# A change to a kernel

A Trainium2 kernel in raw Bass. Each change is traced through the code before it is run; then its result is given, and at the end why.

## The inputs

From the reference program:

~~~python
kernel_name = 'mk_macaron_d1_jaxref_r8_3e8491'
~~~

The reference program's inputs, by name, type and shape:

~~~text
L0_attn_x: float32 [8, 256, 256]
L0_attn_wq_idx: float32 [256, 2048]
L0_attn_wk_idx: float32 [256, 128]
L0_attn_w_iw: float32 [256, 16]
L0_attn_wq: float32 [256, 2048]
L0_attn_wk: float32 [256, 128]
L0_attn_wv: float32 [256, 128]
L0_attn_wo: float32 [2048, 256]
L0_ffn_gate_w: float32 [256, 8]
L0_ffn_w_gate: float32 [8, 256, 176]
L0_ffn_w_up: float32 [8, 256, 176]
L0_ffn_w_down: float32 [8, 176, 256]
L0_ffn_sw_gate: float32 [256, 352]
L0_ffn_sw_up: float32 [256, 352]
L0_ffn_sw_down: float32 [352, 256]
~~~

## The kernel

This version passes the check below. Parts that the changes do not touch are left out, as marked.

~~~python
import numpy as np
import concourse.bass as bass
import concourse.mybir as mybir
from collections import Counter
from contextlib import ExitStack
T = 2048
D = 256
DW = D + 2
NG = 4
GT = 512
NH = 16
NE = 8
HE = 176
NT = 39
NX = 7
BLOCK = 2432
PLACES = ([4608 + BLOCK * e for e in range(8)], [0, 2432, 4864, 8192, 10624, 13056, 16384, 18816])
ROOM = 2176
SPARE = NE * ROOM
CLEAR = 9
CLEARS = -(-(SPARE // 128 + 1) // CLEAR)
WHOLE = -(-(T - NE * 127) // 128)
BATCHES = (((0, 1), (2, 3)), ((0, 1), (2,), (3,)))
NEG = -1e30
MARK = -3e38
SCALE = float(128) ** -0.5
EPS = 1e-5
TILES = [(b, h, 384 * b + 128 * h, 128 * (h + 1)) for b in range(2) for h in range(2)]
APART = ((0, 0, 0), (1, 0, 0), (1, 0, 1))
def order():
    def bring(*names):
        return [("bring", q) for q in names]
    def split(eh, el, *names):
        return [("split", q, eh, el) for q in names]
    def high(*names):
        return [("hi", q, "act") for q in names]
    def low(*names):
        return [("lo", q, "dve") for q in names]
    def lifts(*names):
        return [("lift", q) for q in names if q[3]]
    def centre(key, g, at, *engines):
        k = 4 // len(engines)
        return [("centre", key, g, at, eng, k * i, k) for i, eng in enumerate(engines)]
    def part(n, q):
        return ("ex", n, q // 2, q % 2)
    def scatters(n, *groups):
        return [st for r in range(2) for g in groups for st in
                [("tag", n, g)] * r + [("scatter", n, i, r) for i in range(4 * g, 4 * g + 4)]]
    def marks(n, *groups):
        return [("mark", n, g, 0) for g in groups]
    def spread(n, g, r):
        return [("scatter", n, i, r) for i in range(4 * g, 4 * g + 4)]
    def shared(n, groups, fills, begun=0, between=lambda s, behind: ()):
        tasks = [(g, i) for g in groups for i in range(3)]
        for s in range(len(tasks) + 2):
            if s < len(tasks):
                if s >= begun:
                    yield ("gu", n, *tasks[s])
            yield from between(s, "gu")
            if s < len(tasks):
                yield ("tm", n, *tasks[s])
            yield from between(s, "tm")
            if 1 <= s <= len(tasks):
                yield ("gl", n, *tasks[s - 1])
            if s < len(tasks):
                yield ("gh", n, *tasks[s])
            yield from fills(s, 0)
            if s >= 2:
                yield ("down", n, *tasks[s - 2])
                if tasks[s - 2][1] == 2:
                    yield ("deposit", n, tasks[s - 2][0])
            yield from fills(s, 1)
    def sparse(n, fills):
        for j in range(NT + 2):
# ... lines 75 to 84 left out
            yield from fills(j)
    def prefetch(n):
        return [("fetch", n, j) for j in range(NX - 1)]
    parts = [part(0, 2 * x_ + p) for p in range(2) for x_ in range(NE)]
    def part_of(what, *ks):
        return [(what, 0, (0, 1, 3)[k // 3], k % 3) for k in ks]
    yield from [("load", q) for q in ("x0", "x1", "gw", "ident", "iw")]
# ... lines 92 to 97 left out
    yield from [("logits", 0, 0, 1), ("blank", 0), ("zfill", 0)] + high(("sh", 0, 2)) + [("logits", 0, 1, 3)]
    yield from low(("sh", 0, 1), ("sh", 0, 2)) + [("gu", 0, 0, 0), ("stats", "m0", 12, 2, 12), ("means", 2)]
    yield from [("unturn", 0, 0, 1), ("unturn", 0, 1, 1), ("untwist", 0, 0, 1), ("pick", 0, 0), ("gv", 0, 0, 0)]
    yield from part_of("gu", 1) + part_of("tm", 0) + [("sel", 0, 0), ("shift", 0, 0)] + part_of("gu", 2) + [("squares", 2)]
    yield from part_of("tm", 1) + [("raise", 0, 0), ("stats", "m0", 14, 2, 14)]
    yield from [("count", 0, 0, 6), ("place", 0, 0, 6), ("choose", 0, 0)] + marks(0, 0, 1) + scatters(0, 0, 1)
    yield from [("root", 1, 8, 8)] + part_of("down", 0) + part_of("gu", 3) + [("moments", "m0", 8, 8, 8)]
    yield from part_of("tm", 2) + centre("m0", 3, 12, "dve", "act") + centre("m0", 2, 8, "dve", "act")
    yield from part_of("down", 1) + [("flip", "m0", 3, 6, 7)] + part_of("tm", 3) + high(parts[0])
    yield from [("flip", "m0", 2, 6, 7), ("logits", 0, 3, 1)] + low(parts[0]) + high(parts[1])
    yield from part_of("down", 2) + [("deposit", 0, 0), ("logits", 0, 2, 3)] + high(parts[2])
    yield from [("unturn", 0, 3, 6), ("unturn", 0, 2, 6), ("untwist", 0, 1, 6)]
    yield from high(parts[3]) + part_of("gu", 4) + [("pick", 0, 1)] + part_of("down", 3) + [("sel", 0, 1), ("shift", 0, 1)]
    yield from part_of("tm", 4) + [("raise", 0, 1), ("count", 0, 1, 6), ("place", 0, 1, 6), ("choose", 0, 1)] + marks(0, 2, 3)
    yield from spread(0, 2, 0) + spread(0, 3, 0) + [("tag", 0, 2)] + spread(0, 2, 1) + [("index", 0, 0), ("index", 0, 1)]
    yield from [("tag", 0, 3)] + spread(0, 3, 1) + high(*parts[4:6]) + part_of("gu", 5) + [("tables", 0), ("tail", 0)]
    yield from part_of("tm", 5) + part_of("down", 4) + high(*parts[6:9]) + low(*parts[1:3]) + part_of("gu", 6) + [("offs", 0, 7)]
    yield from low(parts[3]) + part_of("tm", 6) + part_of("down", 5) + [("deposit", 0, 1)] + high(*parts[9:12]) + low(parts[4])
    yield from part_of("gu", 7) + low(*parts[5:7]) + part_of("tm", 7) + part_of("down", 6) + high(*parts[12:16])
    yield from low(*parts[7:9]) + part_of("gu", 8) + low(*parts[9:11]) + lifts(*parts[8:10]) + part_of("tm", 8)
# ... lines 118 to 121 left out
        late = [("sm", 0), ("wqi", 4), ("wqi", 5), ("wqi", 6)]
# ... lines 123 to 154 left out
    yield from centre("a", 0, 0, "dve", "act") + [("gain", 0, 1, 0)]
    def fill3(s, late):
        if (s, late) == (0, 0):
            yield from bring(("wqi", 7))
# ... lines 159 to 168 left out
    yield from (st for st in shared(0, [2], fill3, 2) if st != ("tm", 0, 2, 0))
# ... lines 170 to 173 left out
    def halve(h):
        for name, (_, when) in coming.items():
            if h == when:
                yield from split("act", "dve", name)
        for name, (when, _) in coming.items():
            if h == when:
                yield from bring(name)
# ... lines 181 to 202 left out
    def begin_topk(g):
        left.extend((what, g, b, r) for b in range(2) for what, r in [("best", r) for r in range(4)] + [("mask", 0)])
        return [("causal", g, 0), ("causal", g, 1)]
    def drip(k):
        out = left[:k]
        del left[:k]
        return out
    nextq = [0]
    def ahead_to(U):
        while nextq[0] <= min(U, 63):
            yield ("q", nextq[0])
            nextq[0] += 1
# ... lines 215 to 232 left out
        stats = lambda g, i: [("stats", "m1", 4 * g + 2 * i, 2, 4 * g + 2 * i)]
# ... lines 234 to 291 left out
        elif U in (4, 6):
# ... lines 293 to 338 left out
            if k < len(pieces):
                yield from bring(pieces[k])
        if U in (8, 9):
            yield from centre("a", 3, 12, "act", "act")[U - 8:U - 7]
        if u in (11, 12) and g < 2:
            yield from centre("q", g + 1, 4 * g + 4, "act", "act")[u - 11:u - 10]
        if u == 13 and g < 2:
            yield from begin_topk(g + 2)
        yield from third
    yield from [("gu", 1, 0, 0), ("wo", 61), ("pv", 62), ("flip_p", 63), ("gv", 1, 0, 0), ("wo", 62), ("pv", 63)]
    yield from [("gu", 1, 0, 1), ("wo", 63), ("gv", 1, 0, 1)]
    yield ("second",)
    yield from [("refill", x) for x in range(3, NE)] + [st for st in later if st]
    norm3 = centre("m1", 3, 12, "dve", "act")
    def between4(s, behind):
        if (s, behind) == (0, "gu"):
            yield from [(p, "m1", 12, 4, 12) for p in ("stats", "rough", "moments")] + norm3[:1]
        elif (s, behind) == (0, "tm"):
            yield from norm3[1:]
        elif (s, behind) == (1, "tm"):
            yield ("flip", "m1", 3, 6, 7)
        elif (s, behind) == (3, "gu"):
            yield from [("shift", 1, 2), ("raise", 1, 2), ("count", 1, 2, 7), ("place", 1, 2, 7), ("choose", 1, 2)] + marks(1, 3)
            yield from scatters(1, 3)
    def fill4(s, late):
        if (s, late) == (2, 0):
            yield from [("logits", 1, 3, 6), ("pick", 1, 2), ("sel", 1, 2)]
        elif (s, late) == (4, 0):
            yield ("tables", 1)
        elif (s, late) == (6, 0):
            yield ("offs", 1, 6)
        elif (s, late) == (9, 1):
            yield from prefetch(1) + [("turn_x", 1, 0), ("index", 1, 0)]
        elif (s, late) == (10, 1):
            yield from [("turn_x", 1, 1), ("index", 1, 1)]
    yield from shared(1, [0, 1, 2], fill4, 2, between4)
    def fill5(j):
        if j in (25, 26, 28, 29, 35, 36):
            yield ("read", 1, *divmod((25, 26, 28, 29, 35, 36).index(j), 2))
        elif j == 38:
            yield ("gu", 1, 3, 0)
        elif j == 39:
            yield from [("store", 0, 0), ("tm", 1, 3, 0)]
        if 28 <= j < NT:
            yield sums.pop(0)
    sums = [("sum", 1, g, *divmod(i, 4)) for g in range(2) for i in range(8)]
    yield from sparse(1, fill5)
    yield from [("read", 1, 3, 0), ("read", 1, 3, 1)] + sums + [("store", 1, 0), ("sum", 1, 2, 0), ("sum", 1, 2, 1), ("store", 2, 0)]
    def fill6(s, late):
        if (s, late) == (4, 0):
            yield from [("sum", 1, 3, 0), ("sum", 1, 3, 1)]
    yield from (st for st in shared(1, [3], fill6, 1) if st != ("tm", 1, 3, 0))
    yield from [("store", 3, 0), ("store", 3, 1)]
def buffer(key, g):
    return {"m0": (0, 1, 2, 3), "a": (1, 1, 1, 1), "q": (4, 4, 4, 4), "m1": (1, 5, 0, 6)}[key][g]
def slot(key, g):
    return {"m0": (0, 2, 1, 3), "a": (0, 1, 1, 1), "q": (0, 0, 0, 1), "m1": (4, 5, 0, 1)}[key][g]
def turned(which, g):
    return "q" if which and g in (1, 2) else "a"
def task(st):
    n, g, i = st[1:4]
    return 3 * ((0, 1, 3, 2), (0, 1, 2, 3))[n][g] + i
# ... lines 401 to 461 left out
    def __init__(self, e):
        self.e, self.had = e, {}
    def wait_ge(self, sem, value):
        if value > self.had.get(sem.name, 0):
            self.e.wait_ge(sem, value)
            self.had[sem.name] = value
def macaron_kernel(nc, x, cst_in, row_in, gw_in, wsh_in, wex_in, wqi_in, ws_in, wiw_in, wq_in, wo_in, out):
# ... lines 469 to 473 left out
    ALU = mybir.AluOpType
    ACT = mybir.ActivationFunctionType
    AX = mybir.AxisListType
# ... lines 477 to 479 left out
    with ctx:
        def sb(name, shape, dt=f32, stack=ctx):
            return stack.enter_context(nc.sbuf_tensor(name, shape, dt))
        def dram(name, shape, dt=f32):
            return nc.dram_tensor(name, shape, dt, kind="Internal").ap()
        def carve(arena, o, shape):
            v = arena[:, o:o + int(np.prod(shape))]
            if len(shape) == 2:
                v = v.rearrange("p (a b) -> p a b", b=shape[1])
            elif len(shape) == 3:
                v = v.rearrange("p (a b c) -> p a b c", b=shape[1], c=shape[2])
            return v
        def f(ap):
            return ap.bitcast(f32)
        X = sb("X", [128, 16, D])
        with ExitStack() as fs:
            XN23 = sb("XN23", [128, 2, 4, DW], f32, fs)
        with ExitStack() as fs:
            RAW = sb("RAW", [128, 31232], f32, fs)
        RT = sb("RT", [128, 7168], f32r)
        RR = sb("RR", [128, 24064], f32r)
        R1 = RR[:, 0:21504]
        RAWT, RAWR = RAW[:, 0:7168], RAW[:, 7168:31232]
# ... lines 503 to 509 left out
        SEL = sb("SEL", [128, 16, NE], bf16)
        TOT = sb("TOT", [128, 4, NE], bf16)
        XI = sb("XI", [128, 2, 16], u32)
        IDX = sb("IDX", [128, 8], u32)
        TAGS = sb("TAGS", [128, 2, 16, 2])
# ... lines 515 to 517 left out
        PA = sb("PA", [128, 2816])
        ROW = sb("ROW", [128, 120])
# ... lines 520 to 522 left out
        PS = [ctx.enter_context(nc.psum_tensor(f"ps{i}", [128, 512], f32)) for i in range(8)]
        XG = [dram(f"xg{n}", [SPARE + 128, DW]) for n in range(2)]
        YR = [dram(f"yr{n}", [2 * T + 128 * NT, D]) for n in range(2)]
        KEPT = dram("kept", [NE, 128, BLOCK])
        XN = carve(PA, 0, (4, DW))
# ... lines 528 to 536 left out
        OFF, ROWS, CNTR = (PA[0:1, b + 40 * k:b + 40 * k + num].bitcast(i32) for k, num in enumerate((NT, NT, NE)))
        EPSC = PA[:, b + 88:b + 89]
        assert b + 89 <= 2816
        LG, O1, O2, EX, MS, T1, T2, m1, m2, k1, m1x, ts8, CUT, OC, CF, NUM, BE, IB, BS, gw, wiw, upper = small.values()
# ... lines 541 to 543 left out
        class Work:
            def __init__(self, FA, RA):
                F = lambda o, *shape: carve(FA, o, shape)
                self.YS = F(5 * DW, 4, D)
                o = 5 * DW + 4 * D
                self.SM, self.TM = F(o, 2, GT), F(o + 1024, 2, GT)
                self.S, self.G = F(o, 2, 176), F(o + 352, 2, 256)
                self.XS = [F(DW * k + (o + 864 - 5 * DW if k > 4 else 0), DW) for k in range(NX)]
                self.GH, self.GL = carve(RA, 0, (3, GT)), carve(RA, 1536, (3, GT))
                self.XTH, self.XTL = carve(RA, 0, (3, D)), carve(RA, 768, (3, D))
                self.GTH, self.GTL = carve(RA, 1536, (2, D)), carve(RA, 2048, (2, D))
        with ExitStack() as fs:
            M0 = Work(sb("FA1", [128, 4362], f32, fs), sb("RA1", [128, 3072], f32r, fs))
        with ExitStack() as fs:
            A = lambda name, shape, dt=f32: sb(name, shape, dt, fs)
            SP = A("SP", [128, 2, 2, 384])
            W = [PA[:, 2048:2816], A("W", [128, 768])]
            PTH = R1[:, 16384:17152].rearrange("p (h n) -> p h n", h=2)
            PTL = R1[:, 17152:17920].rearrange("p (h n) -> p h n", h=2)
            OH, OL = R1[:, 17920:18432], R1[:, 18432:18944]
            QIH = R1[:, 18944:19200].rearrange("p (b n) -> p b n", b=2)
            QIL = R1[:, 19200:19456].rearrange("p (b n) -> p b n", b=2)
            QH = R1[:, 19456:20480].rearrange("p (r b n) -> p r b n", r=4, b=2)
            QL = R1[:, 20480:21504].rearrange("p (r b n) -> p r b n", r=4, b=2)
            QF = A("QF", [128, 4, 2, 128])
            KF = A("KF", [128, 2, 128])
            KH, KL = A("KH", [128, GT], f32r), A("KL", [128, GT], f32r)
            VH, VL = A("VH", [128, 4, 128], f32r), A("VL", [128, 4, 128], f32r)
            M8 = A("M8", [128, 4, 8])
            NB, SM, RC = (A(q, [128, 2, 4]) for q in ("NB", "SM", "RC"))
            R = A("R", [128, 2, 384])
            with ExitStack() as gs:
                KIH, KIL = sb("KIH", [128, GT], f32r, gs), sb("KIL", [128, GT], f32r, gs)
                IW = sb("IW", [128, 4, NH], f32, gs)
            with ExitStack() as gs:
                K2 = sb("K2", [128, 4, DW], f32, gs)
            I, IM = PA[:, 0:768], PA[:, 768:1536]
            KIF, QIF = carve(PA, 1536, (2, 128)), carve(PA, 1792, (2, 128))
        with ExitStack() as fs:
            FA = sb("FA", [128, 4362], f32, fs)
            M1 = Work(FA, sb("RA", [128, 3072], f32r, fs))
        MOE = [M0, M1]
        BLANK = [stage[:].rearrange("p a b -> p (a b)")[:, 512:512 + DW], stage[:, 0, 0:DW]]
        IDLE = stage[:, 1, 2:256].bitcast(bf16)
        LT = [stage[0:2 * NE, 0, 0:GT], stage[0:2 * NE, 1, 256:256 + GT]]
        SHELF = [stage[:, 0, 0:512], stage[:, 1, 256:768]]
        NORMED = [XN, xn, XN23[:, 0], XN23[:, 1], carve(stage[:].rearrange("p a b -> p (a b)"), 0, (4, D)),
                  K2, carve(FA, 0, (4, DW))]
        BACK = [XN[:, :, 0:D], xn[:, :, 0:D]]
        BACK += [carve(a_, o, (4, D)) for a_, o in ((RAWT, 4608), (RAWT, 5632), (RAWR, 21504), (RAWR, 22528),
                                                    (RAWR, 0), (RAWR, 1024))]
        SLOTS = [(xh[:, k], xl[:, k]) for k in range(2)]
# ... lines 596 to 608 left out
        S = {q: ctx.enter_context(nc.semaphore(f"s_{q}")) for q in names}
# ... lines 610 to 636 left out
        def plain_parts(n, g):
            return n == 0 and g != 2
        PLAIN = sum(3 for g in range(NG) if plain_parts(0, g))
        def halves_of(name):
            _, w, dst = weight(name)
            if name[0] in ("sh", "dn") and name[1] == 0:
                cols = slice(0, 512) if name[0] == "sh" else slice(512, 768)
                raw = room(("sh", 0, name[2]), 768)[:, cols]
                return dst[:, 0:768][:, cols], dst[:, 768:1536][:, cols], raw
            return dst[:, 0:w], dst[:, w:2 * w], room(name, w)
        def hi_of(name):
            eng, value = upper_of[name]
            return S["hi_" + eng], value
        def lo_of(name):
            eng, value = stored[name]
            return S["lo_" + eng], value
        def span(m, q):
            return slice(4 * BATCHES[m][q][0], 4 * BATCHES[m][q][-1] + 4)
        def fetches(n, j):
            k = j % NX
            return n * len(range(k, NT, NX)) + j // NX + 1
        def stores(n, j):
            k = j % 4
            return n * len(range(k, NT, 4)) + j // 4 + 1
        def settled(lane, m, g):
            num = min(8 * BATCHES[m][[g in q for q in BATCHES[m]].index(True)][-1] + 8 + NE - 1, NT)
            for k in range(4):
                lane.wait_ge(S[f"yst{k}"], 16 * (m * len(range(k, NT, 4)) + len(range(k, num, 4))))
        def own(name):
            return name[2] if name[0] in ("sh", "dn") else 3 + 2 * name[2] + name[3]
        def room(name, w):
            if name[0] == "sh":
                o = 1536 * name[2] + 768
                return (RAWR, RAWT)[name[1]][:, o:o + 768]
            if name[0] == "ex":
                _, n, e, p = name
                o = PLACES[n][e] + (1408 if p else 0) + w
                return RAWR[:, o:o + w]
            return SHELF[landed[name][0]][:, 0:w]
        def arrived(name):
            if name[0] in ("sh", "dn", "ex"):
                return S[f"raw{own(name)}"], 16 * (name[1] + 1)
            return S[f"full{landed[name][0]}"], 16 * landed[name][1]
        GU = [st for st in stages if st[0] == "gu"]
        UP = [("gv", *st[1:]) if st[1:] in APART else st for st in GU]
        TURNS = {}
# ... lines 683 to 685 left out
        LOGITS = {st[1:3]: st for st in stages if st[0] == "logits" and st[1] == 1}
        LOGITS.update({(0, g): st for st in stages if st[0] == "untwist" for g in BATCHES[0][st[2]]})
        WIDE = {st[2]: st for st in stages if st[0] == "logits" and st[1] == 0}
        LAST = [[st for st in stages if st[0] == "count" and st[1] == m][-1] for m in range(2)]
        OFFS = [st for st in stages if st[0] == "offs"]
        PLACED = {(st[1], g): at[st].get("place", 0) + 1 for st in stages if st[0] == "place" for g in BATCHES[st[1]][st[2]]}
        CENTRED = {}
# ... lines 693 to 695 left out
        MARKED = {st[1:]: at[st].get("mark", 0) + 1 for st in stages if st[0] == "mark"}
        WEIGHED = {(st[1], g): at[st].get("choose", 0) + 1 for st in stages if st[0] == "choose"
                   for g in BATCHES[st[1]][st[2]]}
        def returned(m, g, r):
            return YR[m][T * r + 512 * g:T * r + 512 * g + 512, :].rearrange("(p t) d -> p t d", t=4)
        def drained(st, bank):
            return S[f"bank{bank}"], at[st].get(("bank", bank), 0) + 1
        def tm_done(c):
            if c < 0:
                return S["bank2"], 0
            return drained(UP[c], 2 + c % 2)
        def x_split(key, g):
            return [drained(*turn) for turn in TURNS[key, g]]
        def x_unread(key, g):
            if key == "m0":
                return S["gu"], 0
            if key == "a":
                return (S["gu"], (6, 24)[g]) if g < 2 else (S["qip"], 16 * g)
            if key == "q":
                return S["qp"], 16 * g
            return ((S["qip"], 64), (S["qip"], 64), (S["qp"], 48), (S["qp"], 64))[g]
        @block.tensor
        def _(e):
            t = Lane(e)
            regs = {}
            def three(o, pairs, first=True, last=True):
                seq = [q for lh, ll, rh, rl in pairs for q in ((lh, rh), (lh, rl), (ll, rh))]
                for i, (a, c) in enumerate(seq):
                    ins = e.matmul(o, a, c, start=first and i == 0, stop=last and i == len(seq) - 1,
                                   skip_group_check=True)
                return ins
            def plain(o, a, c, start=True, stop=True):
                return e.matmul(o, a, c, start=start, stop=stop, skip_group_check=True)
            def split_x(w, o, h, key, g):
                H, L = SLOTS[slot(key, g)]
                return [(w[:, o + 128 * dc:o + 128 * dc + 128], w[:, h + o + 128 * dc:h + o + 128 * dc + 128],
                         H[:, dc, :], L[:, dc, :]) for dc in range(2)]
            def narrow(bank, key, g, w, k):
                H, L = SLOTS[slot(key, g)]
                for i in range(4):
                    o, tok = 2 * k * i, slice(128 * i, 128 * i + 128)
                    for dc in range(2):
                        plain(PS[bank][:, o:o + 2 * k], H[:, dc, tok], w[:, dc, :], dc == 0, False)
                        ins = plain(PS[bank][:, o:o + k], L[:, dc, tok], w[:, dc, 0:k], False, dc == 1)
                return ins
            def products(bank, b, F, H, L, KXF, KXH, KXL):
                o, kb = PS[bank], slice(256 * b, 256 * b + 256)
                plain(o[:, 0:128], F[:, b, :], KXF[:, b, :])
                return three(o[:, 128:384], [(H[:, b, :], L[:, b, :], KXH[:, kb], KXL[:, kb])])
            for st in stages:
                kind, a, n = st[0], st[1:], at[st]
                def free(bank):
                    t.wait_ge(S[f"bank{bank}"], n.get(("bank", bank), 0))
                    t.wait_ge(S["xres"], n.get(("emptied", bank), 0))
# ... lines 750 to 765 left out
                elif kind == "logits" and a[0] == 0:
# ... lines 767 to 769 left out
                    H, L = SLOTS[slot("m0", g)]
# ... lines 771 to 792 left out
                elif kind == "count":
                    m, q, bank = a
                    groups = BATCHES[m][q]
                    o, num = 4 * groups[0], 4 * len(groups)
                    t.wait_ge(S["selected"], n.get("count", 0) + 1)
                    t.wait_ge(S["ones"], 1)
                    t.wait_ge(S["upperb"], 1)
# ... lines 800 to 824 left out
                elif kind == "down":
# ... lines 826 to 828 left out
                    GH, GL = MOE[m].GH, MOE[m].GL
                    if plain_parts(m, g):
                        t.wait_ge(*tm_done(n.get("down", 0)))
                    else:
                        t.wait_ge(S["gl"], n.get("down", 0) + 1 - PLAIN)
                        t.wait_ge(*lo_of(("dn", 0, i) if m == 0 else ("sh", 1, i)))
                    for c in range(4):
# ... lines 836 to 845 left out
                        ins = plain(y, GL[:, k3, sl], w[:, 512:768], False, i == 2)
                    ins.then_inc(S["down"], 1)
                elif kind == "turn_x":
                    m, j = a
# ... lines 850 to 856 left out
                elif kind == "hidden":
                    m, j = a
                    t.wait_ge(S["off"], m + 1)
                    regs[m, j] = e.value_load(OFF[0:1, j:j + 1], min_val=0, max_val=max(PLACES[m]))
                    t.wait_ge(*drained(("turn_x", m, j), j % 2))
                    if j == 0 and m == 0:
                        for x_ in range(NE):
# ... lines 864 to 870 left out
                    for dc in range(2):
                        H, L = (v[:, j % 3, 128 * dc:128 * dc + 128] for v in (MOE[m].XTH, MOE[m].XTL))
# ... lines 873 to 885 left out
                elif kind == "sink":
# ... lines 887 to 894 left out
                    H, L = MOE[m].GTH[:, j % 2, :], MOE[m].GTL[:, j % 2, :]
# ... lines 896 to 900 left out
                elif kind == "project":
# ... lines 902 to 907 left out
                    H, L = SLOTS[slot(key, g)]
# ... lines 909 to 947 left out
                elif kind == "l":
# ... lines 949 to 954 left out
                    F, H, L = (QF[:, h % 4], QH[:, h % 4], QL[:, h % 4]) if g < 2 else (QIF, QIH, QIL)
# ... lines 956 to 958 left out
                elif kind == "scores":
                    U = a[0]
# ... lines 961 to 964 left out
                    for i in range(2):
# ... lines 966 to 968 left out
                        free(1 + i)
                        products(1 + i, b, QF[:, h % 4], QH[:, h % 4], QL[:, h % 4], KF, KH, KL).then_inc(S["sc"], 1)
                elif kind == "flip_p":
                    U = a[0]
# ... lines 973 to 980 left out
                elif kind == "pv":
                    U = a[0]
                    g, u = divmod(U, 16)
                    b = u % 2
                    t.wait_ge(S["vl"], 2 * g + 2)
                    t.wait_ge(*drained(("flip_p", U), 3))
                    t.wait_ge(*drained(("flip_p", U), 4))
                    free(5)
                    o2 = PS[5][:, :].rearrange("p (h n) -> p h n", h=2)
                    three(o2[:, :, :], [(VH[:, 2 * b, :], VL[:, 2 * b, :], PTH[:, :, 0:256], PTL[:, :, 0:256])],
                          True, False)
                    three(o2[:, :, 128:256], [(VH[:, 2 * b + 1, :], VL[:, 2 * b + 1, :], PTH[:, :, 256:384],
                                               PTL[:, :, 256:384])], False, True).then_inc(S["ov"], 1)
                elif kind == "wo":
                    U = a[0]
                    g, u = divmod(U, 16)
                    j, b = divmod(u, 2)
                    bank = 6 + b
                    t.wait_ge(*drained(("pv", U), 5))
                    if j == 0:
                        free(bank)
                    for i in range(2):
                        h = 2 * j + i
                        t.wait_ge(*lo_of(("wo", h // 2)))
                        w = weight(("wo", h // 2))[2]
                        wh = w[:, 256 * (h % 2):256 * (h % 2) + 256]
# ... lines 1007 to 1015 left out
        def _(e):
            t = Lane(e)
            def copy(o, i):
                return e.activation(o, i, ACT.Copy)
            for st in stages:
# ... lines 1021 to 1027 left out
                elif kind == "logits" and a[0] == 0:
                    m, g, bank = a
                    t.wait_ge(S["turnable"], n.get("logits", 0) + 1)
                    t.wait_ge(S["gate"], n.get("unturn", 0))
                    copy(LT[g % 2], PS[bank][0:2 * NE, :]).then_inc(S[f"bank{bank}"], 1)
# ... lines 1033 to 1037 left out
                elif kind == "centre" and a[3] == "act":
                    key, g, o, _, from_, num = a
                    t.wait_ge(S["rstd"], n["moments"])
                    t.wait_ge(S["xt"], n.get(("flipped", buffer(key, g)), 0))
                    if key == "a":
                        t.wait_ge(S["sct1"], 128)
                    elif key == "q":
                        t.wait_ge(S["lo_pool"], n[("lo", "pool")])
                        t.wait_ge(S["lo_dve"], n[("lo", "dve")])
                    elif (key, g) == ("m1", 1):
                        t.wait_ge(S["lgp"], 128)
# ... lines 1049 to 1057 left out
                elif kind in ("split", "hi") and a[1] == "act":
# ... lines 1059 to 1066 left out
                    high, _, raw = halves_of(name)
                    copy(high, raw).then_inc(S["hi_act"], 1)
                elif kind == "lift":
                    _, w, dst = weight(a[0])
# ... lines 1071 to 1075 left out
                elif kind == "root":
                    k, o, num = a
                    t.wait_ge(S["var"], n["stats"])
                    t.wait_ge(S["spread"], n.get("squares", 0))
                    e.activation(nt[:, o:o + num, 1], mv[:, o:o + num, 1], ACT.Sqrt, bias=EPSC).then_inc(S["rooted"], 1)
# ... lines 1081 to 1097 left out
                elif kind == "raise":
                    r = span(*a)
                    t.wait_ge(S["shifted"], n.get("raise", 0) + 1)
                    e.activation(EX[:, r, :], EX[:, r, :], ACT.Exp).then_inc(S["expd"], 1)
                    e.activation(m2[:, r], m2[:, r], ACT.Exp).then_inc(S["raised"], 1)
                elif kind == "tm":
                    m, g, i = a
                    s, c = task(st), n.get("tm", 0)
                    t.wait_ge(S["gu"], 2 * c + 1)
                    t.wait_ge(*tm_done(c - 2))
                    t.wait_ge(S["tg"], n.get("turn_g", 0))
                    t.wait_ge(S["idx"], n.get("sink", 0))
                    e.activation(MOE[m].SM[:, s % 2, :], PS[s % 2][:, :], ACT.Silu).then_inc(S[f"bank{s % 2}"], 1)
                elif kind == "gh":
                    m, g, i = a
                    s, c = task(st), n.get("gh", 0) + PLAIN
                    t.wait_ge(*tm_done(c))
                    t.wait_ge(S["down"], c - 2)
                    copy(MOE[m].GH[:, s % 3, :], MOE[m].TM[:, s % 2, :]).then_inc(S["gh"], 1)
                elif kind == "turn_x":
                    m, j = a
                    c = NT * m + j
                    t.wait_ge(S["tx"], c + 1)
                    t.wait_ge(S["hid"], c - 2)
                    if j < 2 and m:
                        t.wait_ge(S["down"], n["down"])
                    copy(MOE[m].XTH[:, j % 3, :], PS[j % 2][:, 0:256]).then_inc(S["xth"], 1)
                elif kind == "hidden":
# ... lines 1126 to 1129 left out
                    if j == 0:
                        t.wait_ge(*tm_done(n["tm"] - 1))
                    e.activation(MOE[m].S[:, j % 2, :], PS[2 + j % 2][:, 0:176], ACT.Silu).then_inc(S["sil"], 1)
                elif kind == "turn_g":
# ... lines 1134 to 1143 left out
                elif kind == "attention":
                    t.wait_ge(S["down"], n["down"])
                    t.wait_ge(S["kept"], 16 * NE)
                    t.wait_ge(S["gl"], n["gl"])
                    for k in range(4):
                        t.wait_ge(S[f"yst{k}"], 16 * len(range(k, NT, 4)))
# ... lines 1150 to 1152 left out
                elif kind == "project":
                    which, g = a
                    c = n.get("project", 0)
                    XF, XH = ((KIF, KIH), (KF, KH))[which]
                    t.wait_ge(S["kproj"], c + 1)
                    t.wait_ge(S["lgp"], 2 * n.get("l", 0) if which == 0 else 0)
                    t.wait_ge(S["sc"], 2 * n.get("scores", 0) if which == 1 else 0)
                    bank = banks(st)[0]
                    p2 = PS[bank][:, :].rearrange("p (b n) -> p b n", b=2)
# ... lines 1162 to 1171 left out
                elif kind in ("qi", "q"):
                    if kind == "qi":
# ... lines 1174 to 1176 left out
                        if g < 2:
                            F, H = QF[:, h % 4], QH[:, h % 4]
                            t.wait_ge(S["lgp"], 2 * (c - 3))
                        else:
                            F, H = QIF, QIH
                            t.wait_ge(S["lgp"], 2 * c)
                    else:
                        c = a[0]
                        h = c % 16
                        F, H = QF[:, h % 4], QH[:, h % 4]
                        t.wait_ge(S["qp"], c + 1)
                        t.wait_ge(S["lgp"], 58 + 2 * h if c < 4 else 0)
                        t.wait_ge(S["sc"], 4 * ((c - 4) // 2) + 3 + c % 2 if c >= 4 else 0)
                    p2 = PS[banks(st)[0]][:, :].rearrange("p (b z n) -> p b z n", b=2, z=2)
                    copy(F, p2[:, :, 0, :]).then_inc(S["qif" if kind == "qi" else "qf"], 1)
# ... lines 1192 to 1200 left out
                elif kind == "scores":
                    U = a[0]
# ... lines 1203 to 1211 left out
                elif kind == "flip_p":
                    U = a[0]
                    for i in range(2):
                        t.wait_ge(S["pt"], 2 * U + i + 1)
                        t.wait_ge(S["ov"], U)
                        copy(PTH[:, i, :], PS[3 + i][:, 0:384]).then_inc(S["pth"], 1)
                elif kind == "pv":
                    U = a[0]
                    t.wait_ge(S["ov"], U + 1)
                    t.wait_ge(S["y"], U)
                    copy(OH, PS[5][:, :]).then_inc(S["oh"], 1)
        @block.vector
        def _(e):
# ... lines 1225 to 1227 left out
            def then(ins):
                own[0] += 1
                ins.then_inc(S["dve"], 1)
                return own[0]
            def after(value):
                t.wait_ge(S["dve"], value)
            def tt(o, p, q, alu):
                return e.tensor_tensor(o, p, q, alu)
            def ts(o, i, p, q, o1, o2=ALU.bypass):
                return e.tensor_scalar(o, i, p, q, o1, o2) if q is not None else e.tensor_scalar(o, i, p, None, o1)
            for st in stages:
                kind, a, n = st[0], st[1:], at[st]
                def x_ready(key, g):
                    if key == "m0":
                        t.wait_ge(S[f"x{g}"], 16)
                    elif key == "a" and g:
                        t.wait_ge(S[f"gain{g}"], 32)
                    else:
                        t.wait_ge(S["xres"], whole[0 if key == "a" else "a", g])
# ... lines 1247 to 1279 left out
                elif kind in ("rough", "moments"):
# ... lines 1281 to 1284 left out
                    if key == "m0":
                        t.wait_ge(S["var"], n["stats"])
                        t.wait_ge(S["spread"], n.get("squares", 0))
                        then(ts(va, mv[:, q, 1], EPS, None, ALU.add))
# ... lines 1289 to 1307 left out
                elif kind == "centre" and a[3] == "dve":
                    key, g, o, _, from_, num = a
                    t.wait_ge(S["rstd"], n["moments"])
                    t.wait_ge(S["xt"], n.get(("flipped", buffer(key, g)), 0))
                    if key == "a":
# ... lines 1313 to 1319 left out
                elif kind in ("split", "lo") and a[-1] == "dve":
                    name = a[0]
                    t.wait_ge(*hi_of(name))
                    if name[0] == "dn":
                        t.wait_ge(S["down"], PLAIN)
                    high, low, raw = halves_of(name)
                    tt(low, raw, f(high), ALU.subtract).then_inc(S["lo_dve"], 1)
                elif kind in ("flip", "half"):
                    key, g = a[0:2]
                    H, L = SLOTS[slot(key, g)]
# ... lines 1330 to 1341 left out
                elif kind == "logits" and a[0] == 1:
                    m, g, bank = a
                    t.wait_ge(S["gate"], n.get("logits", 0) + 1)
                    t.wait_ge(S["lgp"], 128)
                    t.wait_ge(S["bias"], 16)
# ... lines 1347 to 1387 left out
                elif kind == "place":
# ... lines 1389 to 1393 left out
                    ps = PS[bank]
                    t.wait_ge(S["cnt"], n.get("place", 0) + 1)
                    if m:
                        for g in range(4):
# ... lines 1398 to 1408 left out
                    ins.then_inc(S[f"bank{bank}"], 1)
                    t.wait_ge(*drained(("count",) + a, bank))
                    c1 = then(tt(T1[:, r, :], MS[:, r, :], O1[:, r, :], ALU.mult))
                    c2 = then(tt(T2[:, r, :], MS[:, r, :], O2[:, r, :], ALU.mult))
# ... lines 1413 to 1420 left out
                elif kind == "tables":
# ... lines 1422 to 1425 left out
                    flat = lambda v: v.rearrange("p k e -> p (k e)")
                    t.wait_ge(S["xi"], n["place"])
                    then(e.memset(CF[:, 0, :], 0.0))
                    c = then(ts(cut, cut, 7, None, ALU.logical_shift_right))
# ... lines 1430 to 1464 left out
                elif kind == "shift":
# ... lines 1466 to 1470 left out
                    after(c)
                    tt(EX[:, r, :], LG[:, r, :], across(m1), ALU.subtract).then_inc(S["shifted"], 1)
                elif kind == "choose":
                    m = a[0]
                    r = span(*a)
                    after(own[0])
                    t.wait_ge(S["xi"], n["place"])
                    if m:
                        for g in range(4):
                            t.wait_ge(S[f"sct{g}"], 128)
                    t.wait_ge(S["expd"], n.get("choose", 0) + 1)
                    c = then(e.tensor_reduce(k1[:, r], EX[:, r, :], AX.X, ALU.add))
                    after(c)
# ... lines 1484 to 1486 left out
                    after(c)
                    t.wait_ge(S["raised"], n.get("choose", 0) + 1)
                    tt(W2[:, 1, r], W2[:, 0, r], m2[:, r], ALU.mult).then_inc(S["weights"], 1)
                elif kind == "mark":
# ... lines 1491 to 1500 left out
                elif kind == "tm":
# ... lines 1502 to 1506 left out
                    if plain_parts(*GU[max(c - 2, 0)][1:3]):
                        t.wait_ge(S["down"], c - 1)
                    else:
                        t.wait_ge(S["gl"], c - 1 - PLAIN)
                    tt(MOE[m].TM[:, s % 2, :], MOE[m].SM[:, s % 2, :], PS[bank][:, :], ALU.mult).then_inc(
                        S[f"bank{bank}"], 1)
                elif kind == "gl":
                    m, g, i = a
                    s, c = task(st), n.get("gl", 0) + PLAIN
                    t.wait_ge(S["gh"], c + 1 - PLAIN)
                    t.wait_ge(S["sink"], n.get("sink", 0))
                    t.wait_ge(S["down"], c - 2)
                    tt(MOE[m].GL[:, s % 3, :], MOE[m].TM[:, s % 2, :], f(MOE[m].GH[:, s % 3, :]),
                       ALU.subtract).then_inc(S["gl"], 1)
                elif kind == "deposit":
                    m, g = a
                    t.wait_ge(S["down"], n["down"])
                    for b in range(2):
                        xs = X[:, 4 * g + 2 * b:4 * g + 2 * b + 2, :]
# ... lines 1526 to 1529 left out
                elif kind == "turn_x":
# ... lines 1531 to 1533 left out
                    if j < 2 and m:
                        t.wait_ge(S["down"], n["down"])
                    tt(MOE[m].XTL[:, j % 3, :], PS[j % 2][:, 0:256], f(MOE[m].XTH[:, j % 3, :]),
                       ALU.subtract).then_inc(S[f"bank{j % 2}"], 1)
# ... lines 1538 to 1583 left out
                elif kind == "project":
                    which, g = a
                    c = n.get("project", 0)
                    XH, XL = ((KIH, KIL), (KH, KL))[which]
# ... lines 1588 to 1610 left out
                elif kind in ("qi", "q"):
                    if kind == "qi":
                        g, h = a
                        H, L = (QH[:, h % 4], QL[:, h % 4]) if g < 2 else (QIH, QIL)
                        t.wait_ge(S["qih"], 16 * g + h + 1)
                    else:
                        H, L = QH[:, a[0] % 4], QL[:, a[0] % 4]
# ... lines 1618 to 1664 left out
                elif kind == "scores":
                    U = a[0]
# ... lines 1667 to 1680 left out
                elif kind == "scale":
                    U = a[0]
# ... lines 1683 to 1686 left out
                elif kind == "flip_p":
                    U = a[0]
# ... lines 1689 to 1692 left out
                elif kind == "pv":
                    U = a[0]
                    t.wait_ge(S["oh"], U + 1)
                    tt(OL, PS[5][:, :], f(OH), ALU.subtract).then_inc(S["bank5"], 1)
                elif kind == "wo" and a[0] % 16 >= 14:
                    U = a[0]
# ... lines 1699 to 1705 left out
        def _(e):
            t = Lane(e)
            own = [0]
            def then(ins):
                own[0] += 1
                ins.then_inc(S["pool"], 1)
                t.wait_ge(S["pool"], own[0])
            for st in stages:
# ... lines 1714 to 1735 left out
                        then(e.tensor_copy(NORMED[buffer("m0", g)][:, :, D + 1], token[:, 4 * g:4 * g + 4]))
# ... lines 1737 to 1792 left out
                elif kind == "scale":
                    U = a[0]
# ... lines 1795 to 1899 left out
def kernel(**inputs):
# ... lines 1901 to 1905 left out
    def halves(w):
        return w.reshape(2, 128, w.shape[1]).transpose(1, 0, 2)
    def shared(w):
        w = _np.concatenate([w, _np.zeros((D, 32), w.dtype)], axis=1)
        return halves(w).reshape(128, 2, 3, 128).transpose(2, 0, 1, 3).reshape(3, 128, 256)
    down = _np.concatenate([a["ffn_sw_down"], _np.zeros((32, D), a["ffn_sw_down"].dtype)], axis=0).reshape(3, 128, D)
    wsh = _np.concatenate([shared(a["ffn_sw_gate"]), shared(a["ffn_sw_up"]), down], axis=2)
    def by_pairs(w):
        return halves(w).reshape(128, 2, 8, 2, 128).transpose(2, 0, 3, 1, 4).reshape(8, 128, 512)
    gu = _np.concatenate([a["ffn_w_gate"], a["ffn_w_up"]], axis=2).reshape(NE, 2, 128, 2 * HE)
    gu = gu.transpose(0, 2, 1, 3).reshape(NE, 128, 4 * HE)
# ... lines 1917 to 1941 left out
    for name in arrays:
        arrays[name] = _np.ascontiguousarray(arrays[name])
        args.append(nc.dram_tensor(name, arrays[name].shape, _mybir.dt.from_np(arrays[name].dtype),
                                   kind="ExternalInput").ap())
    args.append(nc.dram_tensor("out_0", (T, D), _mybir.dt.float32, kind="ExternalOutput").ap())
# ... lines 1947 to 1950 left out
~~~

## The check

Each version is built for the chip and then run in the instruction-level simulator with its race detector on. The run must end, and the outputs must be finite and agree with the reference within bounds. A version can fail by a data race, a semaphore race, a deadlock, NaN or inf, wrong values, a read of memory that it has not written, or a refusal by the build. The simulator fills memory that was never written with NaN and refuses most reads of bytes that still belong to an earlier tile. The race detector takes semaphore waits and drains, with what follows from them, as order. Queue order serves between TensorE's matmuls and transposes, except in the row-tile case below; on another engine it does not order a compute instruction's write after an earlier compute instruction's read, whatever the distance. It also counts as data races, when nothing orders them, two engines on one PSUM bank and 32-partition quadrant, reads included; two matmuls from different row tiles of one tiling mode into one bank and quadrant; and two Pool instructions in which different Q7 cores both read or both write the same 16 partitions, the cores being counted from each operand's start partition. A wait on an engine's compute instruction covers its earlier compute instructions. Most reads of SBUF or PSUM bytes last written under another tensor's name are refused, padding included.

## Change 1, to the kernel above

~~~diff
--- before.py
+++ after.py
@@ -26,7 +26,7 @@
 SCALE = float(128) ** -0.5
 EPS = 1e-5
 TILES = [(b, h, 384 * b + 128 * h, 128 * (h + 1)) for b in range(2) for h in range(2)]
-APART = ((0, 0, 0), (1, 0, 0), (1, 0, 1))
+APART = ((0, 0, 0), (1, 0, 0), (1, 0, 1), (1, 1, 0))
 def order():
     def bring(*names):
         return [("bring", q) for q in names]
@@ -104,8 +104,8 @@
     yield from [("root", 1, 8, 8)] + part_of("down", 0) + part_of("gu", 3) + [("moments", "m0", 8, 8, 8)]
     yield from part_of("tm", 2) + centre("m0", 3, 12, "dve", "act") + centre("m0", 2, 8, "dve", "act")
     yield from part_of("down", 1) + [("flip", "m0", 3, 6, 7)] + part_of("tm", 3) + high(parts[0])
-    yield from [("flip", "m0", 2, 6, 7), ("logits", 0, 3, 1)] + low(parts[0]) + high(parts[1])
-    yield from part_of("down", 2) + [("deposit", 0, 0), ("logits", 0, 2, 3)] + high(parts[2])
+    yield from part_of("down", 2) + [("flip", "m0", 2, 6, 7), ("logits", 0, 3, 1)] + low(parts[0]) + high(parts[1])
+    yield from [("deposit", 0, 0), ("logits", 0, 2, 3)] + high(parts[2])
     yield from [("unturn", 0, 3, 6), ("unturn", 0, 2, 6), ("untwist", 0, 1, 6)]
     yield from high(parts[3]) + part_of("gu", 4) + [("pick", 0, 1)] + part_of("down", 3) + [("sel", 0, 1), ("shift", 0, 1)]
     yield from part_of("tm", 4) + [("raise", 0, 1), ("count", 0, 1, 6), ("place", 0, 1, 6), ("choose", 0, 1)] + marks(0, 2, 3)
@@ -345,33 +345,32 @@
         if u == 13 and g < 2:
             yield from begin_topk(g + 2)
         yield from third
-    yield from [("gu", 1, 0, 0), ("wo", 61), ("pv", 62), ("flip_p", 63), ("gv", 1, 0, 0), ("wo", 62), ("pv", 63)]
-    yield from [("gu", 1, 0, 1), ("wo", 63), ("gv", 1, 0, 1)]
+    def task_of(what, *ks):
+        return [(what, 1, k // 3, k % 3) for k in ks]
+    yield from task_of("gu", 0) + [("wo", 61), ("pv", 62), ("flip_p", 63)] + task_of("gv", 0) + task_of("tm", 0)
+    yield from [("wo", 62), ("pv", 63)] + task_of("gu", 1) + task_of("gh", 0) + task_of("gl", 0) + [("wo", 63)]
     yield ("second",)
     yield from [("refill", x) for x in range(3, NE)] + [st for st in later if st]
-    norm3 = centre("m1", 3, 12, "dve", "act")
-    def between4(s, behind):
-        if (s, behind) == (0, "gu"):
-            yield from [(p, "m1", 12, 4, 12) for p in ("stats", "rough", "moments")] + norm3[:1]
-        elif (s, behind) == (0, "tm"):
-            yield from norm3[1:]
-        elif (s, behind) == (1, "tm"):
-            yield ("flip", "m1", 3, 6, 7)
-        elif (s, behind) == (3, "gu"):
-            yield from [("shift", 1, 2), ("raise", 1, 2), ("count", 1, 2, 7), ("place", 1, 2, 7), ("choose", 1, 2)] + marks(1, 3)
-            yield from scatters(1, 3)
-    def fill4(s, late):
-        if (s, late) == (2, 0):
-            yield from [("logits", 1, 3, 6), ("pick", 1, 2), ("sel", 1, 2)]
-        elif (s, late) == (4, 0):
+    yield from task_of("gv", 1) + [("stats", "m1", 12, 4, 12)] + task_of("gu", 2) + task_of("tm", 1)
+    yield from [("rough", "m1", 12, 4, 12), ("moments", "m1", 12, 4, 12)] + task_of("gh", 1) + task_of("down", 0)
+    yield from centre("m1", 3, 12, "dve", "act") + task_of("gu", 3) + [("flip", "m1", 3, 6, 7)] + task_of("gv", 3)
+    yield from task_of("tm", 2) + task_of("gl", 1) + [("logits", 1, 3, 6)] + task_of("tm", 3)
+    yield from task_of("gh", 2) + task_of("gl", 2) + [("pick", 1, 2), ("sel", 1, 2)] + task_of("gh", 3) + task_of("down", 1)
+    yield from task_of("gu", 4) + [("shift", 1, 2), ("raise", 1, 2), ("count", 1, 2, 7), ("place", 1, 2, 7), ("choose", 1, 2)]
+    yield from marks(1, 3) + scatters(1, 3) + task_of("tm", 4) + task_of("gl", 3) + task_of("gh", 4) + task_of("down", 2)
+    yield ("deposit", 1, 0)
+    for k in range(5, 9):
+        yield from task_of("gu", k) + task_of("tm", k) + task_of("gl", k - 1) + task_of("gh", k)
+        if k == 5:
             yield ("tables", 1)
-        elif (s, late) == (6, 0):
+        yield from task_of("down", k - 2)
+        if k == 5:
             yield ("offs", 1, 6)
-        elif (s, late) == (9, 1):
-            yield from prefetch(1) + [("turn_x", 1, 0), ("index", 1, 0)]
-        elif (s, late) == (10, 1):
-            yield from [("turn_x", 1, 1), ("index", 1, 1)]
-    yield from shared(1, [0, 1, 2], fill4, 2, between4)
+        elif k == 7:
+            yield ("deposit", 1, 1)
+    yield from prefetch(1) + [("turn_x", 1, 0), ("index", 1, 0)]
+    yield from task_of("gl", 8) + task_of("down", 7) + [("turn_x", 1, 1), ("index", 1, 1)] + task_of("down", 8)
+    yield ("deposit", 1, 2)
     def fill5(j):
         if j in (25, 26, 28, 29, 35, 36):
             yield ("read", 1, *divmod((25, 26, 28, 29, 35, 36).index(j), 2))
@@ -1106,6 +1105,8 @@
                     t.wait_ge(S["gu"], 2 * c + 1)
                     t.wait_ge(*tm_done(c - 2))
                     t.wait_ge(S["tg"], n.get("turn_g", 0))
+                    if m:
+                        t.wait_ge(S["sc"], 128)
                     t.wait_ge(S["idx"], n.get("sink", 0))
                     e.activation(MOE[m].SM[:, s % 2, :], PS[s % 2][:, :], ACT.Silu).then_inc(S[f"bank{s % 2}"], 1)
                 elif kind == "gh":
@@ -1113,6 +1114,8 @@
                     s, c = task(st), n.get("gh", 0) + PLAIN
                     t.wait_ge(*tm_done(c))
                     t.wait_ge(S["down"], c - 2)
+                    if m:
+                        t.wait_ge(S["ov"], 64)
                     copy(MOE[m].GH[:, s % 3, :], MOE[m].TM[:, s % 2, :]).then_inc(S["gh"], 1)
                 elif kind == "turn_x":
                     m, j = a
~~~

### Trace

1. The hunks.
 - `APART` gains (1,1,0). This touches `UP`, `tm_done`, and the gate/up split of task 3 of the second MoE (banks 1 and 3).
 - In the first MoE, `down` 2 moves ahead of `flip` m0 2, `logits` 0 3, `low(parts[0])` and `high(parts[1])`.
 - The tail of attention and groups 0..2 of the second MoE are written out by `task_of`. tm 0, gh 0 and gl 0 move before `("second",)`. The centre, flip, logits, prefetch, turn_x and down stages also move.
 - Scalar `tm` gains a wait on `sc` 128 for m=1.
 - Scalar `gh` gains a wait on `ov` 64 for m=1.

2. `APART`. The tensor order is gu0, gv0, gu1, gv1, gu2, gu3, gv3, gu4. Does `S["gu"]` still mean 2c+1 at the gate? Twelve tasks of n=0 give 24. Task 0 has c=12 and waits for 25, and task 3 has c=15 and waits for 31. Gates and ups alternate without interleaving, so the counts hold. `UP[15]` becomes ("gv",1,1,0), which is emitted, so `drained(UP[15], 3)` has an entry. stands; the bodies of `banks` and `tally` are left out.

3. First-MoE hunk. `down` 2 waits on `tm_done(2)`, and tm 2 is emitted two lines earlier. The stages it passes use banks 6, 7 and 1, and `deposit` still follows it with `wait_ge(S["down"], n["down"])` = 3. Nothing printed between depends on the old place.

4. Addresses for the early tm 0, in floats from the common base of the closed stacks.
 - SP 0..1536, W 1536..2304, QF 2304..3328, KF to 3584, KH to 4096, KL to 4608, VH to 5120, VL to 5632, M8/NB/SM/RC to 5688, R to 6456, then K2.
 - FA is 0..4362, with `SM` at 2314..3338 and `TM` at 3338..4362. RA starts at about 4368.
 - SM therefore covers QF and KF, and TM covers KF, KH and KL. Are their last readers done? They are the tensor engine's scores, two increments per U, 128 in all. The new line `t.wait_ge(S["sc"], 128)` covers SM. The vector tm reads SM, so TM follows through that dependence (its wait lines, 1502-1506, are left out).

5. gh 0 writes GH[0] at 4368..4880, over KL and VH. VH is read by pv up to U=63, and `t.wait_ge(S["ov"], 64)` orders that. pv 63 is emitted before gh 0, so no cycle arises. gl 0 writes GL[0] at 5904..6416, inside R. It waits on `gh`, which follows `ov` 64, which follows flip_p 63 and pv 63. GL[0] stops short of K2 at 6456.

6. Liveness of the pipeline.
 - Vector tm at c waits `gl >= c-1-9`. tm 2 needs gl 0, tm 3 needs gl 1, tm 4 needs gl 2, tm 6 needs gl 4, and each is emitted earlier.
 - gh s waits `down >= 10+s`. gh 3 needs down 0, gh 4 needs down 1, gh 5 needs down 2, gh 8 needs down 5. All are earlier in the list.
 - down 0 needs gl 0, down 3 (k=5) needs gl 3, and down 6 (k=8) needs gl 6 from k=7. down 7 needs gl 7, which is in k=8.
 - Deposits follow downs 2, 5 and 8. No cycle is visible.

7. wo 63 comes after gl 0. Vector pv 63 precedes gl 0, and scalar pv 63 precedes gh 0, so wo 63's operand OL arrives. The tensor order there is unchanged.

8. The end of group 2. Old `shared` at s=9 emitted gl 8, down 7, then `prefetch(1)` and turn_x 0. At s=10 it emitted down 8, then turn_x 1. In the new code the loop ends at k=8 with down 6. Then come prefetch, turn_x 0, index 0, gl 8, down 7, turn_x 1, index 1 and down 8. Do the buffers of turn_x still belong to a live GH?
 - `self.GH, self.GL = carve(RA, 0, (3, GT)), carve(RA, 1536, (3, GT))`: GH[0] is 0..512, GH[1] 512..1024, GH[2] 1024..1536.
 - `self.XTH, self.XTL = carve(RA, 0, (3, D)), carve(RA, 768, (3, D))`: XTH[0] is 0..256, XTL[0] 768..1024, XTH[1] 256..512, XTL[1] 1024..1280.
 - Task 7 has s%3 = 1, so down 7 reads GH[1] = 512..1024. Task 8 has s%3 = 2, so down 8 reads GH[2].

9. turn_x (1,0) on the vector engine does `t.wait_ge(S["down"], n["down"])`, where n["down"] counts the downs ahead of it: 12 + 7 = 19, that is through down 6. Then `tt(MOE[m].XTL[:, j % 3, :], ...)` writes RA 768..1024, the upper half of GH[1]. Down 7 is the 20th. On the tensor engine it is issued after turn_x 0's transposes, and it waits only for `gl` (gl 7) and the weight. Nothing printed makes the XTL[0] write wait for down 7, and nothing makes down 7 wait before the write. The tail of task 7's hidden values may be replaced before it is read.

10. Could scalar turn_x close this? It waits `down` 19 too and writes XTH[0] in GH[0], last read by down 6, which is covered. Only the XTL half is open. `hid >= c-2` refers to n=0's sparse tasks and gives nothing about down 7. Lines 1531-1533 are left out, but a wait there on the 20th down would sit beside a redundant printed one.

11. turn_x (1,1): n["down"] = 20, through down 7. XTL[1] = 1024..1280 lies in GH[2], still to be read by down 8. The same hole appears a second time, and the old order had down 8 ahead of it.

12. Prefetch: XS[5] starts at 1290+1888 = 3178 and ends at 3436, covering SM[1]'s end and TM[0]'s first 98 floats. gl 8 reads TM[0] (s=8) and now comes after the fetch. The fetch's waits are left out, so this stays open and is not needed for the verdict.

13. Weighing. The early tm/gh/gl are covered by `sc` and `ov`, and the counts of the pipeline hold. The moved turn_x stages take a `down` count that is one short of the GH slot their XTL overwrites. The race detector should meet the vector write of XTL[0] against the tensor read of GH[1] by down 7. Wrong values would be the consequence behind it. The forecast is a data race.

Verdict before the run: it fails with a data race (chance of passing: 10 in 100).

### Result

The version failed with a data race.

~~~text
RaceCondition: Single-core race (core 0)
WRITE(RA) without proper synchronization with prior op READ(RA) which is PE instruction #4802, but this WRITE is only synchronized with PE instructions through #4794.
Prior Instruction I-7957 :  PE Matmult out=[dt.float32@ps5_set:[[512, 128], [1, 256]]] in=[dt.float32r@RT_set+2816:[[7168, 128], [1, 256]], dt.float32r@RA_set+768:[[3072, 128], [1, 128]]] start_tensor_calc=False stop_tensor_calc=False tile_size=(128, 128) tile_position=(0, 0) 
Current Instruction I-17240 : DVE TensorTensor wait:S[s_down]>=19 out=[dt.float32r@RA_set+768:[[3072, 128], [1, 256]]] in=[dt.float32@ps0_set:[[512, 128], [1, 256]], dt.float32@RA_set:[[3072, 128], [1, 256]]] op=AluOpType.subtract  update:S[s_bank0]++1
~~~

## Trying a fix

Step 9 found it: `s_down>=19` covers `down` 6 (#4794), while #4802, a matmul of `down` 7, still reads GH[1] at `RA_set+768`. Step 11's slip and step 12's `prefetch` before `gl` 8 have the same remedy: the former relative order of these stages.

~~~diff
--- before.py
+++ after.py
@@ -369,7 +369,6 @@
         elif k == 7:
             yield ("deposit", 1, 1)
-    yield from prefetch(1) + [("turn_x", 1, 0), ("index", 1, 0)]
-    yield from task_of("gl", 8) + task_of("down", 7) + [("turn_x", 1, 1), ("index", 1, 1)] + task_of("down", 8)
-    yield ("deposit", 1, 2)
+    yield from task_of("gl", 8) + task_of("down", 7) + prefetch(1) + [("turn_x", 1, 0), ("index", 1, 0)]
+    yield from task_of("down", 8) + [("deposit", 1, 2), ("turn_x", 1, 1), ("index", 1, 1)]
     def fill5(j):
         if j in (25, 26, 28, 29, 35, 36):
~~~

The first `turn_x` now waits for `down` 20 and the second for 21, so XTL[0] and XTL[1] follow the reads of GH[1] and GH[2]. The prefetch follows `gl` 8, the last reader of TM[0]. `down` 7 and 8 stand ahead of the transposes that wait on them, so no cycle arises. The left-out fetch waits and a fault later in the sparse part are the remaining risk. Chance of passing: 85 in 100.

The patched version passed the check.

The patched version passed, so no cycle arose. The counts of 20 and 21 follow from the emission order, and the pass agrees with them; it was not run on a chip. The try gives #4794 to `down` 6, which the message does not: the transposes of `turn_x` 0 stand between `down` 6 and `down` 7 on the tensor engine, so #4794 may be one of them. It comes before #4802 either way. The patch cures the fault: the existing waits now include the last readers of `GH[1]` and `GH[2]`. It gives up the overlap of `turn_x` 0 with `down` 7, and of `turn_x` 1 with `down` 8, and the prefetch ahead of `gl` 8, and keeps the change outside the end of group 2. In the forecast, "the transposes that wait on them" is loose: the printed waits are those of the scalar and vector `turn_x` lines. Whether the fetch needed its move rests on left-out waits.

## Why change 1 failed

The deciding rule comes from the code: `n["down"]` counts the downs emitted ahead of the stage, so `t.wait_ge(S["down"], n["down"])` protects the overlaid bytes only if their last reader is among them. Before the change, `fill4` at (9, 1) and (10, 1) put the two `turn_x` stages behind `down` 7 and `down` 8.

A chip is exposed too: the Trainium skill's page "Trainium Architecture — The Big Picture" says that the engines run in parallel and that unsynchronized access to the same memory is a real hazard. `down` 7 could read gathered token data instead of hidden values.

The trace in hindsight. The forecast of a data race was right. Steps 8 and 9 decided it, and they hold.

Step 11's second fault, `XTL[1]` in `GH[2]`, was not reached by a message. The patched version lacks it, since `down` 8 now precedes `turn_x` 1.

Step 12's doubt rested on left-out waits. It names `XS[5]`; by the same layout `XS[6]`, 3436..3694, lies wholly in `TM[0]`. The patched version puts `gl` 8 before the prefetch, so the result leaves open whether the failing order was unsafe there.

Steps 2, 4 and 10 also leaned partly on left-out lines. The pass supports the `sc` 128 and `ov` 64 waits and the pipeline counts of steps 4 to 6 in the simulator.

To carry over. When stages are reordered in a kernel whose wait values are counted from emission order, recompute the wait of each writer that moved or whose readers moved. Check that this wait, or another order that the writer already has, covers the last reader of every buffer overlaid on the bytes it writes, low half as well as high half.
